# A change to a kernel

A Trainium2 kernel in raw Bass. Each change is traced through the code before it is run; then its result is given, and at the end why.

## The inputs

The reference program's inputs, by name, type and shape:

~~~text
L0_attn_x: float32 [16, 1024, 256]
L0_attn_W_qkv: float32 [256, 768]
L0_attn_b_qkv: float32 [768]
L0_attn_W_proj: float32 [256, 256]
L0_attn_b_proj: float32 [256]
L0_ffn_W_r: float32 [256, 256]
L0_ffn_W_k: float32 [256, 256]
L0_ffn_W_v: float32 [256, 256]
L0_ffn_mu_r: float32 [256]
L0_ffn_mu_k: float32 [256]
~~~

## The kernel

This version passes the check below. Parts that the changes do not touch are left out, as marked.

~~~python
from contextlib import ExitStack
import numpy as np
import concourse.bass as bass
import concourse.mybir as mybir
F32 = mybir.dt.float32
BF16 = mybir.dt.bfloat16
ALU = mybir.AluOpType
ACT = mybir.ActivationFunctionType
P = 128
B, T, C = 16, 1024, 256
H, HS = 16, 16
EPS = 1e-5
CC = C // P
TT = T // P
CH = 256
CT = CH // P
NCH = T // CH
G = 4
NG = H // G
QC = 512
NQC = T // QC
KQ = QC // P
TERMS_Q = (0, 0, 0, 1, 1, 2)
TERMS_K = (0, 1, 2, 0, 1, 0)
NT = len(TERMS_Q)
KR = NT * HS
NP = 3
VW = HS + 1
# ... lines 29 to 31 left out
NS, NM, ND = 2, 3, 2
XR = 3
RS = 3
TICKS = [(qc, kb) for qc in range(NQC) for kb in range(KQ * (qc + 1))]
NTK = len(TICKS)
GSLOTS = NTK * G
BSLOTS = NG * GSLOTS
PV_AT = 2
MAX_ORDER = [i for k in range(TT // 2) for i in (TT - 1 - k, k)]
UNITS = [(i, j, piece) for i in MAX_ORDER for j in range(G) for piece in range(i // KQ + 1)]
NU = len(UNITS)
LEAD = 11
# ... lines 44 to 51 stand in the diff
        self.steps = {}
        self.order = []
        self.ffn = [(0, c, 0) for c in range(NCH)]
        for b in range(nb):
# ... lines 56 to 65 stand in the diff
            if b == self.nb - 1:
# ... lines 67 to 78 stand in the diff
            t = self.release(b, c, second)
            i = b * NCH + c
# ... lines 81 to 93 stand in the diff
            s("PE", "f_V", p, 4, t, ("f_R", p, 0), ("f_relu", p, 3))
            s("DVE", "f_u", p, 0.7, t, ("f_V", p, 1), ("f_tanh", p, 2))
            s("POOL", "f_xadd", p, 1.2, t, ("f_u", p, 2))
            if second:
                s("SP", "store", i, 1, t, ("f_xadd", p, 2))
                if b + XR < nb:
                    s("SP", "load", i + XR * NCH, 1, t, ("store", i, 5))
# ... lines 101 to 131 stand in the diff
            s("ACT", "m_copy", n, 0.3, at - LEAD + 2, ("m_T", n, 1))
            s("SP", "m_rows", n, 1, at - LEAD + 2, ("m_copy", n, 1))
            for qc in range(NQC):
                k = NQC * n + qc
                done = at + G * sum(KQ * (q + 1) for q in range(qc + 1)) + PV_AT
                s("ACT", "y_copy", k, 0.6, done + 1, ("y_mul", k - 1, 1))
                s("SP", "y_out", k, 1, done + 1, ("y_copy", k, 1))
                s("DVE", "y_recip", k, 0.3, done + 1, ("y_out", k, 4))
                s("SP", "y_back", k, 1, done + 1, ("y_recip", k, 1), ("y_mul", k - 1, 1))
                s("DVE", "y_shuf", k, 0.8, done + 1, ("y_back", k, 4))
                before = (b - 1) * NCH + 2 * qc + 1 if n % NG == 0 else -1
                s("POOL", "y_mul", k, 1.3, done + 1, ("y_shuf", k, 2), ("p_P", before, 1))
# ... lines 144 to 163 stand in the diff
                todo.sort(reverse=True)
# ... lines 165 to 171 stand in the diff
            for e in self.RATE:
                boost = 2.5 if slot < MAX_FROM or slot >= self.nb * BSLOTS else 1.7 if slot < 0 else 1.0
# ... lines 174 to 192 stand in the diff
                        left -= amount
                        credit[e] -= amount
                        if left <= 0:
                            self.slots[current] = slot
                            todo -= 1
                            current = None
# ... lines 199 to 226 stand in the diff
                    todo -= 1
            slot += 1
            assert slot < self.nb * BSLOTS + 2000, [k for k in self.steps if k not in self.slots][:20]
        self.end = slot
        for n in range(self.nb * NG):
            assert self.slots[f"rows{NT - 1}", n] + 6 <= n * GSLOTS + MAX_FROM, ("rows", n)
# ... lines 233 to 240 left out
class Once:
    def __init__(self, eng):
        self.eng, self.past = eng, {}
    def wait_ge(self, sem, value):
        if value > self.past.get(sem.name, 0):
            self.past[sem.name] = value
            self.eng.wait_ge(sem, value)
def macaron(nc, x, w_r, w_k, w_v, mu_r, mu_k, w_qk, b_qk, w_vv, b_v, w_p, b_p, rope_c, rope_s, out, nb=B):
    plan = Plan(nb)
    n_groups = nb * NG
    n_ticks = n_groups * NTK
    ctx = ExitStack()
    with ctx:
        def sb(name, shape, dt=F32):
            return ctx.enter_context(nc.sbuf_tensor(name, shape, dt))
# ... lines 256 to 265 stand in the diff
        ast_sb = sb("ast_sb", [P, CT, 6])
        fmv_sb = sb("fmv_sb", [P, 2, CT, 2])
        amv_sb = sb("amv_sb", [P, CT, 2])
        frs_sb = sb("frs_sb", [P, 2, CT])
# ... lines 270 to 277 stand in the diff
        pt_sb = sb("pt_sb", [P, 2, G, QC])
        yt_sb = sb("yt_sb", [P, QC])
        den_sb = sb("den_sb", [P, 2, G * QC // P])
        rden_sb = sb("rden_sb", [P, QC])
        yn_sb = sb("yn_sb", [P, NG, T])
        mx_sb = sb("mx_sb", [P, 2, 2, G * TT])
# ... lines 284 to 289 left out
        wqk_sb = sb("wqk_sb", [P, CC, 2 * C])
        wvv_sb = sb("wvv_sb", [P, CC, C])
# ... lines 292 to 294 left out
        bqk_sb = sb("bqk_sb", [P, 4])
# ... lines 296 to 304 left out
        ps_d = ctx.enter_context(nc.psum_tensor("ps_d", [P, ND, QC], F32))
        consts_ffn = sem("consts_ffn")
        consts = sem("consts")
        zeroed = sem("zeroed")
        set_pool = sem("set_pool")
        set_dve = sem("set_dve")
        x_in = [[sem(f"x_in{r}_{c}") for c in range(NCH)] for r in range(XR)]
        x_out = [[sem(f"x_out{r}_{c}") for c in range(NCH)] for r in range(XR)]
        made = [sem(f"made{d}") for d in range(ND)]
        taken = [sem(f"taken{d}") for d in range(ND)]
        f_stat, f_mean, f_eps, f_rstd, f_xt = sem("f_stat"), sem("f_mean"), sem("f_eps"), sem("f_rstd"), sem("f_xt")
# ... lines 316 to 324 stand in the diff
        max_made, max_taken, m_part = sem("max_made"), sem("max_taken"), sem("m_part")
        y_taken, y_recip, y_shuf, y_mul = sem("y_taken"), sem("y_recip"), sem("y_shuf"), sem("y_mul")
        den_out = [sem("den_out0"), sem("den_out1")]
        den_in = [sem("den_in0"), sem("den_in1")]
        def made_by(name, i):
            return made[plan.bank[name, i]], plan.nth[name, i] + 1
        def taken_from(name, i):
            return taken[plan.bank[name, i]], plan.nth[name, i] + 1
        def halves(n):
            return slice(n * CH, (n + 1) * CH)
        def product_of(name, i):
# ... lines 336 to 341 stand in the diff
            return x_in[b % XR][c], 16 * (b // XR + 1)
        def rows_ready(n):
            return rows_in[n % RS], 16 * 2 * NT * (n // RS + 1)
        def mrows_ready(n):
            return mrows_in[n % RS], 16 * (n // RS + 1)
# ... lines 347 to 357 left out
            u = slot - MAX_FROM
            return u if 0 <= u < n_groups * NU else None
        def piece_of(u):
            n, m = divmod(u, NU)
            i, j, piece = UNITS[m]
# ... lines 363 to 369 stand in the diff
        @block.sync
        def _(eng):
            sp = Once(eng)
            def load(b, c):
                src = x[b].rearrange("(t p) c -> p t c", p=P)[:, c * CT:(c + 1) * CT, :]
                sp.wait_ge(x_out[b % XR][c], 16 * (b // XR))
                eng.dma_start(x_chunk(b, c), src).then_inc(x_in[b % XR][c], 16)
            def chunked(w):
                return w.rearrange("(c p) n -> p c n", p=P)
            for c in range(NCH):
                load(0, c)
                if c == 0:
                    for dst, src in ((wr_sb[:, :, :], chunked(w_r)), (wk_sb[:, :, :], chunked(w_k)),
                                     (wv_sb[:, :, :], chunked(w_v)), (mur_sb[:, :], mu_r), (muk_sb[:, :], mu_k)):
                        eng.dma_start(dst, src).then_inc(consts_ffn, 16)
            for dst, src in ((wqk_sb[:, :, :], chunked(w_qk)), (wvv_sb[:, :, :], chunked(w_vv)), (bqk_sb[:, :], b_qk),
                             (bv_sb[:, :], b_v.broadcast_to([P, C])), (cos_sb[:, :], rope_c), (sin_sb[:, :], rope_s)):
                eng.dma_start(dst, src).then_inc(consts, 16)
            sp.wait_ge(zeroed, 1)
            for h in range(H):
                g, j = divmod(h, G)
                eng.dma_start(wp_sb[32 * j:32 * j + HS, g, :], w_p[h * HS:(h + 1) * HS, :]).then_inc(consts, 16)
            eng.dma_start(wp_sb[HS:HS + 1, 0, :], b_p).then_inc(consts, 16)
# ... lines 393 to 395 left out
            for slot in slots:
                for name, i in plan.at["SP"].get(slot, ()):
                    if name == "store":
                        b, c = divmod(i, NCH)
                        dst = out[b].rearrange("(t p) c -> p t c", p=P)[:, c * CT:(c + 1) * CT, :]
                        sp.wait_ge(f_xadd, plan.ffn_at[b, c, 1] + 1)
# ... lines 402 to 424 stand in the diff
                                      mt_sb[0:NP * G * TT, i % 2, :]).then_inc(mrows_in[i % RS], 16)
                    elif name == "y_out":
                        sp.wait_ge(y_taken, i + 1)
                        eng.dma_start(den_sb[:, i % 2, :], yt_sb[HS:HS + 32 * (G - 1) + 1:32, :]).then_inc(den_out[i % 2], 16)
                    elif name == "y_back":
                        sp.wait_ge(y_recip, i + 1)
                        sp.wait_ge(y_mul, i)
                        eng.dma_start(rden_sb[0:32 * (G - 1) + 1:32, :], den_sb[:, i % 2, :]).then_inc(den_in[i % 2], 16)
            for b in range(max(0, nb - XR), nb):
                for c in range(NCH):
                    sp.wait_ge(x_out[b % XR][c], 16 * (b // XR + 1))
        @block.tensor
        def _(eng):
# ... lines 438 to 441 left out
            def score(slot):
                n, k, qc, kb, q0, width = tick_of(slot)
                j = slot % G
                pe.wait_ge(*rows_ready(n))
                pe.wait_ge(*mrows_ready(n))
                pe.wait_ge(exped, slot - NS + 1)
                eng.matmul(ps_s[:, slot % NS, 0:width], kr_sb[0:KR + NP, n % RS, j, kb * P:(kb + 1) * P],
                           qr_sb[0:KR + NP, n % RS, j, q0:q0 + width], start=True, stop=True).then_inc(scored, 1)
# ... lines 450 to 455 left out
            def pv(tick):
# ... lines 457 to 462 left out
                pe.wait_ge(*taken_from("a_V", b * NCH + kb // CT))
# ... lines 464 to 470 left out
            def transposes(dst, src):
                for cc in range(CC):
                    for t in range(CT):
                        last = eng.transpose(dst[:, cc * CH + t * P:cc * CH + (t + 1) * P],
                                             src[:, t, cc * P:(cc + 1) * P], id_sb[:, :])
                return last
            def dense(name, i, u):
                d = plan.bank[name, i]
                if u == 0:
                    pe.wait_ge(taken[d], plan.nth[name, i])
                ps = ps_d[:, d, :]
                h, cc = divmod(u, CC)
# ... lines 483 to 493 stand in the diff
                    eng.transpose(ps[:, 0:P // 2].bitcast(BF16)[0:NP * G * TT, :],
                                  mp_sb[:, i % 2, :, :].rearrange("p i n -> p (i n)"), idb_sb[:, :]).then_inc(made[d], 1)
                    return
                if name == "p_P":
                    t, g = divmod(u, NG)
                    b, c = divmod(i, NCH)
                    pe.wait_ge(y_mul, NQC * (b * NG + NG - 1) + c // 2 + 1)
                    mm = eng.matmul(ps[:, halves(t)], yn_sb[:, g, (c * CT + t) * P:(c * CT + t + 1) * P], wp_sb[:, g, :],
                                    start=(g == 0), stop=(g == NG - 1))
                    if u == CT * NG - 1:
                        mm.then_inc(made[d], 1)
                    return
                if name == "f_K":
                    pe.wait_ge(f_xk, i + 1)
                    mm = eng.matmul(ps[:, rows], wk_sb[:, cc, cols], ka_sb[:, i % 2, cc, :], start=(cc == 0), stop=(cc == CC - 1))
                elif name == "f_R":
                    pe.wait_ge(f_xr, i + 1)
                    mm = eng.matmul(ps[:, rows], dif_sb[:, i % 2, cc, cols], wr_sb[:, cc, :], start=(cc == 0), stop=(cc == CC - 1))
# ... lines 512 to 525 stand in the diff
                if 0 <= slot < n_ticks * G:
                    score(slot)
                for name, i, u in plan.at["PE"].get(slot, ()):
                    dense(name, i, u)
                if unit_of(slot) is not None:
# ... lines 531 to 534 left out
        def _(eng):
# ... lines 536 to 544 left out
            def dense(name, i):
                if name == "f_xn":
                    d = plan.bank["f_T", i]
                    act.wait_ge(*made_by("f_T", i))
                    act.wait_ge(f_xr, i - 1)
                    act.wait_ge(f_carry, i)
                    eng.activation(fxn_sb[:, i % 2, :, 1:CH + 1], two(ps_d[:, d, :]), ACT.Copy).then_inc(taken[d], 1)
                elif name == "f_relu":
                    d = plan.bank["f_K", i]
                    act.wait_ge(*made_by("f_K", i))
                    eng.activation(ka_sb[:, i % 2, :, :], two(ps_d[:, d, :]), ACT.Relu).then_inc(taken[d], 1)
                    act.wait_ge(*taken_from("f_K", i))
                    eng.activation(ka_sb[:, i % 2, :, :], ka_sb[:, i % 2, :, :], ACT.Square).then_inc(f_square, 1)
                elif name == "f_tanh":
                    d = plan.bank["f_R", i]
                    act.wait_ge(*made_by("f_R", i))
                    eng.activation(dif_sb[:, i % 2, :, :], two(ps_d[:, d, :]), ACT.Tanh, scale=0.5).then_inc(taken[d], 1)
# ... lines 562 to 595 stand in the diff
                    act.wait_ge(*made_by("m_T", i))
                    if i > 1:
                        act.wait_ge(*mrows_ready(i - 2))
                    eng.activation(mt_sb[0:rows, i % 2, :], ps_d[:, d, 0:P // 2].bitcast(BF16)[0:rows, :], ACT.Copy).then_inc(taken[d], 1)
                elif name == "y_copy":
# ... lines 601 to 603 left out
                    eng.activation(yt_sb[:, :], ps_y[:, :], ACT.Copy).then_inc(y_taken, 1)
# ... lines 605 to 610 left out
        def _(eng):
# ... lines 612 to 614 left out
            eng.tensor_scalar(wv_sb[:, :, :], wv_sb[:, :, :], 0.25, None, ALU.mult).then_inc(set_dve, 1)
# ... lines 616 to 623 left out
                                         mx_sb[:, n % 2, piece, j * TT + i:j * TT + i + 1]).then_inc(max_taken, 1)
            def dense(name, i):
                if name == "f_stats":
                    b, c, second = plan.ffn[i]
                    if second:
# ... lines 629 to 634 stand in the diff
                    dve.wait_ge(f_rstd, i - 1)
                    for t in range(CT):
                        eng.bn_aggr(fmv_sb[:, i % 2, t, :], fst_sb[:, t, :]).then_inc(f_mean, 1)
                elif name == "f_xt":
# ... lines 639 to 648 stand in the diff
                    dve.wait_ge(f_dif, i + 1)
                    if i > 1:
                        dve.wait_ge(*made_by("f_V", i - 2))
                    for cc in range(CC):
                        mixed = eng.scalar_tensor_tensor(out=ka_sb[:, i % 2, cc, :], in0=dif_sb[:, i % 2, cc, :],
                                                         scalar=muk_sb[:, cc:cc + 1], in1=fxn_sb[:, i % 2, cc, 0:CH],
                                                         op0=ALU.mult, op1=ALU.add)
                    mixed.then_inc(f_xk, 1)
                elif name == "f_xr":
                    dve.wait_ge(f_xk, i + 1)
# ... lines 659 to 663 left out
                elif name == "f_u":
                    dve.wait_ge(*taken_from("f_R", i))
                    dve.wait_ge(*made_by("f_V", i))
                    eng.scalar_tensor_tensor(out=dif_sb[:, i % 2, :, :], in0=dif_sb[:, i % 2, :, :], scalar=1.0,
                                             in1=two(product_of("f_V", i)), op0=ALU.add,
                                             op1=ALU.mult).then_inc(taken[plan.bank["f_V", i]], 1)
# ... lines 670 to 675 stand in the diff
                    dve.wait_ge(a_rstd, i)
                    for t in range(CT):
                        eng.bn_aggr(amv_sb[:, t, :], ast_sb[:, t, :]).then_inc(a_mean, 1)
                elif name == "a_xt":
# ... lines 680 to 701 stand in the diff
                    dve.wait_ge(*made_by("a_V", i))
                    dve.wait_ge(pved, (b - 1) * NG * NTK)
                    for t in range(CT):
                        dst = v_sb[:, b % 2, c * CT + t, 0:H * VW].rearrange("p (h w) -> p h w", w=VW)[:, :, 0:HS]
                        v = eng.tensor_tensor(dst, ps_d[:, d, halves(t)].rearrange("p (h d) -> p h d", d=HS),
                                              bv_sb[:, :].rearrange("p (h d) -> p h d", d=HS), ALU.add)
                    v.then_inc(taken[d], 1)
                elif name == "xp":
                    b, c = divmod(i, NCH)
                    dve.wait_ge(*made_by("p_P", i))
                    eng.tensor_tensor(x_chunk(b, c), x_chunk(b, c), two(product_of("p_P", i)), ALU.add).then_inc(taken[plan.bank["p_P", i]], 1)
                elif name == "m_fin":
# ... lines 714 to 718 left out
                    if i > 1:
                        dve.wait_ge(*made_by("m_T", i - 2))
                    eng.tensor_scalar(hi, mx_sb[:, i % 2, 0, :], -1.0, None, ALU.mult).then_inc(m_part, 1)
                    dve.wait_ge(m_part, 5 * i + 2)
                    eng.scalar_tensor_tensor(out=mres_sb[:, :], in0=mx_sb[:, i % 2, 0, :], scalar=-1.0, in1=hi,
                                             op0=ALU.mult, op1=ALU.subtract).then_inc(m_part, 1)
# ... lines 725 to 727 left out
                    eng.tensor_tensor(lo, mres_sb[:, :], mid, ALU.subtract).then_inc(m_part, 1)
# ... lines 729 to 740 left out
        def _(eng):
# ... lines 742 to 765 left out
            def dense(name, i):
                if name == "f_rstd":
                    pool.wait_ge(f_mean, CT * (i + 1))
                    pool.wait_ge(f_xt, i - 1)
                    eng.tensor_scalar(frs_sb[:, i % 2, :], fmv_sb[:, i % 2, :, 1], EPS, None, ALU.add).then_inc(f_eps, 1)
                    pool.wait_ge(f_eps, i + 1)
                    eng.tensor_tensor(frs_sb[:, i % 2, :], frs_sb[:, i % 2, :], mhalf_sb[:, :], ALU.pow).then_inc(f_rstd, 1)
                elif name == "f_dif":
                    b, c, second = plan.ffn[i]
                    first = fxn_sb[:, i % 2, :, 0:1]
                    pool.wait_ge(*taken_from("f_T", i))
                    if c == 0:
                        eng.memset(first, 0.0).then_inc(f_carry, 1)
                    else:
                        eng.tensor_copy(first, fxn_sb[:, (i + 1) % 2, :, CH:CH + 1]).then_inc(f_carry, 1)
                    pool.wait_ge(f_carry, i + 1)
                    pool.wait_ge(f_xadd, i - 1)
                    eng.tensor_tensor(dif_sb[:, i % 2, :, :], fxn_sb[:, i % 2, :, 1:CH + 1], fxn_sb[:, i % 2, :, 0:CH],
                                      ALU.subtract).then_inc(f_dif, 1)
                elif name == "f_xadd":
                    b, c, second = plan.ffn[i]
                    pool.wait_ge(*taken_from("f_V", i))
                    eng.tensor_tensor(x_chunk(b, c), x_chunk(b, c), dif_sb[:, i % 2, :, :], ALU.add).then_inc(f_xadd, 1)
                elif name == "a_rstd":
                    pool.wait_ge(a_mean, CT * (i + 1))
                    pool.wait_ge(a_xt, i)
# ... lines 792 to 813 stand in the diff
                    pool.wait_ge(y_shuf, i + 1)
                    if g == 0 and b > 0:
                        pool.wait_ge(*made_by("p_P", (b - 1) * NCH + 2 * qc))
                        pool.wait_ge(*made_by("p_P", (b - 1) * NCH + 2 * qc + 1))
                    eng.tensor_tensor(yn_sb[:, g, qc * QC:(qc + 1) * QC], yt_sb[:, :], rden_sb[:, :], ALU.mult).then_inc(y_mul, 1)
# ... lines 819 to 823 left out
def rope_tables():
# ... lines 825 to 828 left out
    cos, sin = np.cos(ang).T, np.sin(ang).T
    signed = np.stack([-sin, sin])
    cos = np.broadcast_to(cos[None, None, :, None, :], (2, 2, HS // 2, G, T))
    signed = np.broadcast_to(signed[None, :, :, None, :], (2, 2, HS // 2, G, T))
    return (np.ascontiguousarray(cos.reshape(P, T), dtype=np.float32),
            np.ascontiguousarray(signed.reshape(P, T), dtype=np.float32))
# ... lines 835 to 861 left out
~~~

## The check

Each version is built for the chip and then run in the instruction-level simulator with its race detector on. The run must end, and the outputs must be finite and agree with the reference within bounds. A version can fail by a data race, a semaphore race, a deadlock, NaN or inf, wrong values, a read of memory that it has not written, or a refusal by the build. The simulator fills memory that was never written with NaN and refuses most reads of bytes that still belong to an earlier tile. The race detector takes semaphore waits and drains, with what follows from them, as order. Queue order serves between TensorE's matmuls and transposes, except in the row-tile case below; on another engine it does not order a compute instruction's write after an earlier compute instruction's read, whatever the distance. It also counts as data races, when nothing orders them, two engines on one PSUM bank and 32-partition quadrant, reads included; two matmuls from different row tiles of one tiling mode into one bank and quadrant; and two Pool instructions in which different Q7 cores both read or both write the same 16 partitions, the cores being counted from each operand's start partition. A wait on an engine's compute instruction covers its earlier compute instructions. Most reads of SBUF or PSUM bytes last written under another tensor's name are refused, padding included.

## Change 1, to the kernel above

~~~diff
--- before.py
+++ after.py
@@ -44,8 +44,9 @@
 MAX_FROM = -(NU + LEAD)
 FIRST = -176
 class Plan:
-    RATE = {"PE": 1.4, "ACT": 0.62, "DVE": 0.65, "POOL": 0.9, "SP": 1.4}
-    AHEAD = {"PE": 3.2, "ACT": 1.2, "DVE": 1.2, "POOL": 1.2, "SP": 1.4}
+    RATE = {"PE": 1.25, "ACT": 0.5, "DVE": 0.6, "POOL": 0.85, "SP": 1.4}
+    AHEAD = {"PE": 1.5, "ACT": 0.6, "DVE": 0.6, "POOL": 0.8, "SP": 1.4}
+    EARLY = 16
     def __init__(self, nb):
         self.nb = nb
         self.slots = {}
@@ -56,10 +57,14 @@
             self.ffn += [(b + 1, c, 0) for c in range(NCH) if b + 1 < nb] + [(b - 1, c, 1) for c in range(NCH) if b > 0]
         self.ffn += [(nb - 1, c, 1) for c in range(NCH)]
         self.ffn_at = {k: p for p, k in enumerate(self.ffn)}
-        self.bank, self.nth = {}, {}
+        self.bank, self.nth, self.xt_before = {}, {}, {}
         self.place()
     def step(self, engine, name, i, cost, start, *after):
-        self.steps[name, i] = [engine, cost, start, [(n, k, lag) for n, k, lag in after if k >= 0]]
+        turn = 0 if name[0] in "my" else 1 if name[:4] == "rows" else 2
+        early = start - self.EARLY if turn == 2 else start
+        if name == "a_bv":
+            early = max(early, (i // NCH - 1) * BSLOTS + PV_AT + 1)
+        self.steps[name, i] = [engine, cost, (turn, start), early, [(n, k, lag) for n, k, lag in after if k >= 0]]
     def release(self, b, c, second):
         at = b * BSLOTS
         if second:
@@ -67,12 +72,12 @@
                 return at + 160 + 8 * c
             if b == self.nb - 2:
                 return at + BSLOTS + 16 + 24 * c
-            return at + BSLOTS + 84 + 21 * c
+            return at + BSLOTS + 92 + 25 * c
         if b == 0:
             return FIRST + 5 * c
         if b == 1:
             return -60 + 20 * c
-        return at - BSLOTS - 22 + 12 * c
+        return at - BSLOTS - 20 + 15 * c
     def describe(self):
         nb, s = self.nb, self.step
         for p, (b, c, second) in enumerate(self.ffn):
@@ -81,13 +86,13 @@
             came = ("xp", i, 2) if second else ("load", i, 8 if b else 0)
             s("DVE", "f_stats", p, 1.0, t, came, ("f_rstd", p - 2, 1), ("f_stats", p - 1, 0))
             s("POOL", "f_rstd", p, 0.9, t, ("f_stats", p, 2), ("f_xt", p - 2, 1))
-            s("DVE", "f_xt", p, 0.9, t, ("f_rstd", p, 2), ("f_T", p - 1, 1))
-            s("PE", "f_T", p, 0.5, t, ("f_xt", p, 2))
+            s("DVE", "f_xt", p, 0.9, t, ("f_rstd", p, 2))
+            s("PE", "f_T", p, 0.5, t, ("f_xt", p, 3))
             s("ACT", "f_xn", p, 0.6, t, ("f_T", p, 1), ("f_xr", p - 2, 1), ("f_dif", p - 1, 1))
             s("POOL", "f_dif", p, 1.2, t, ("f_xn", p, 2), ("f_R", p - 2, 1), ("f_xadd", p - 2, 1))
             s("DVE", "f_xk", p, 1.0, t, ("f_dif", p, 2), ("f_V", p - 2, 1))
             s("DVE", "f_xr", p, 1.0, t, ("f_xk", p, 0))
-            s("PE", "f_K", p, 4, t, ("f_xk", p, 2))
+            s("PE", "f_K", p, 4, t, ("f_xk", p, 3))
             s("ACT", "f_relu", p, 1.2, t, ("f_K", p, 1))
             s("PE", "f_R", p, 4, t, ("f_K", p, 0), ("f_xr", p, 2))
             s("ACT", "f_tanh", p, 0.6, t, ("f_R", p, 1))
@@ -101,31 +106,33 @@
         for b in range(nb):
             for c in range(NCH):
                 i = b * NCH + c
-                t = FIRST + 24 + 8 * c if b == 0 else (b - 1) * BSLOTS + 20 + 14 * c
+                t = FIRST + 24 + 6 * c if b == 0 else (b - 1) * BSLOTS + 2 + 16 * c
                 s("DVE", "a_stats", i, 1.0, t, ("f_xadd", self.ffn_at[b, c, 0], 2), ("a_rstd", i - 1, 1))
                 s("POOL", "a_rstd", i, 0.9, t, ("a_stats", i, 2), ("a_xt", i - 1, 1))
-                s("DVE", "a_xt", i, 0.9, t, ("a_rstd", i, 2), ("a_T", i - 1, 1))
-                s("PE", "a_T", i, 0.5, t, ("a_xt", i, 2))
-                s("ACT", "a_xn", i, 0.6, t, ("a_T", i, 1), ("a_V", i - 2, 1), ("a_q", i - 2, 1), ("a_k", i - 2, 1))
-                for n, m in ("qk", "kq"):
-                    s("PE", "a_" + n, i, 4, t, ("a_xn", i, 2), ("a_low" + n, i - 1, 0))
-                    s("ACT", "a_bias" + n, i, 0.95, t, ("a_" + n, i, 1), ("a_low" + n, i - 1, 1))
-                    s("SP", "a_swap" + n, i, 3.2, t, ("a_bias" + n, i, 1), ("a_add" + n, i - 1, 1))
-                    s("POOL", "a_cos" + n, i, 1.3, t, ("a_swap" + n, i, 3))
-                    s("DVE", "a_sin" + n, i, 0.8, t, ("a_swap" + n, i, 4))
-                    s("DVE", "a_add" + n, i, 0.9, t, ("a_cos" + n, i, 2), ("a_sin" + n, i, 0))
-                    s("ACT", "a_hi" + n, i, 0.65, t, ("a_add" + n, i, 2), (f"rows{NT - 1}", NG * b - 1, 7))
-                    s("POOL", "a_rest" + n, i, 1.2, t, ("a_hi" + n, i, 1))
-                    s("ACT", "a_mid" + n, i, 0.65, t, ("a_rest" + n, i, 2))
-                    s("POOL", "a_low" + n, i, 1.2, t, ("a_mid" + n, i, 1))
+                s("DVE", "a_xt", i, 0.9, t, ("a_rstd", i, 2))
+                s("PE", "a_T", i, 0.5, t, ("a_xt", i, 3))
+                s("ACT", "a_xn", i, 0.6, t, ("a_T", i, 1), ("a_V", i - NCH, 1), ("r_QK", (b - 1) * 2 * NCH + NCH + c, 1))
                 s("PE", "a_V", i, 4, t, ("a_xn", i, 2))
                 s("DVE", "a_bv", i, 0.85, t, ("a_V", i, 1))
-                self.steps["a_bv", i][2] = max(t, (b - 1) * BSLOTS + PV_AT + 1)
+            for pair in range(2):
+                for c in range(NCH):
+                    i = (2 * b + pair) * NCH + c
+                    t = FIRST + 32 + 6 * c + 24 * pair if b == 0 else (b - 1) * BSLOTS + (104 + 22 * c if pair else 8 + 16 * c)
+                    s("PE", "r_QK", i, 4, t, ("a_xn", b * NCH + c, 2))
+                    s("ACT", "r_bias", i, 0.95, t, ("r_QK", i, 1), ("r_low", i - 2, 1))
+                    s("SP", "r_swap", i, 3.2, t, ("r_bias", i, 1), ("r_add", i - 1, 1))
+                    s("POOL", "r_cos", i, 1.3, t, ("r_swap", i, 4))
+                    s("DVE", "r_sin", i, 0.8, t, ("r_swap", i, 5))
+                    s("DVE", "r_add", i, 0.9, t, ("r_cos", i, 2), ("r_sin", i, 0))
+                    s("ACT", "r_hi", i, 0.65, t, ("r_add", i, 2), (f"rows{NT - 1}", NG * (b - 1) + 2 * pair + 1, 7))
+                    s("POOL", "r_rest", i, 1.2, t, ("r_hi", i, 2))
+                    s("ACT", "r_mid", i, 0.65, t, ("r_rest", i, 2))
+                    s("POOL", "r_low", i, 1.2, t, ("r_mid", i, 2))
         for n in range(nb * NG):
             at, b = n * GSLOTS, n // NG
-            last = b * NCH + NCH - 1
+            last = (2 * b + n % NG // 2) * NCH + NCH - 1
             for t in range(NT):
-                s("SP", f"rows{t}", n, 1.6, max(FIRST, at - 2 * GSLOTS + 1), ("a_lowq", last, 2), ("a_lowk", last, 2),
+                s("SP", f"rows{t}", n, 1.6, max(FIRST, at - 2 * GSLOTS + 1), ("r_low", last, 2),
                   (f"rows{t - 1}", n if t else -1, 0))
             s("DVE", "m_fin", n, 1.5, at - LEAD + 1)
             s("PE", "m_T", n, 0.5, at - LEAD + 2, ("m_fin", n, 2))
@@ -144,20 +151,27 @@
         for b in range(nb):
             for c in range(NCH):
                 i = b * NCH + c
-                t = (b + 1) * BSLOTS - 14 + 4 * c
+                t = (b + 1) * BSLOTS - 24 + 4 * c + 16 * (c // 2)
                 s("PE", "p_P", i, 8, t, ("y_mul", NQC * (b * NG + NG - 1) + c // 2, 3))
                 s("DVE", "xp", i, 0.7, t, ("p_P", i, 1))
         for i in range(min(nb, XR) * NCH):
             self.slots["load", i] = FIRST - 20
             self.steps.pop(("load", i), None)
-    READER = {"f_T": "f_xn", "f_K": "f_relu", "f_R": "f_tanh", "f_V": "f_u", "a_T": "a_xn", "a_q": "a_biasq",
-              "a_k": "a_biask", "a_V": "a_bv", "p_P": "xp", "m_T": "m_copy"}
+    READER = {"f_T": "f_xn", "f_K": "f_relu", "f_R": "f_tanh", "f_V": "f_u", "a_T": "a_xn", "r_QK": "r_bias",
+              "a_V": "a_bv", "p_P": "xp", "m_T": "m_copy"}
+    def can_make(self, name, i, slot):
+        _, _, _, early, after = self.steps[name, i]
+        _, _, _, early_too, after_too = self.steps[self.READER[name], i]
+        return early <= slot and early_too <= slot + 4 and self.ready(slot, after) and self.ready(
+            slot + 3, [x for x in after_too if x[0] not in (name, "f_tanh")])
+    def T_OF(self, key):
+        return key[0][:2] + "T", key[1]
     def ready(self, slot, after):
         return all(k in self.slots and self.slots[k] + lag <= slot for k, lag in (((n, i), lag) for n, i, lag in after))
     def place(self):
         self.describe()
         chains = {}
-        for (name, i), (engine, cost, start, after) in self.steps.items():
+        for (name, i), (engine, *_) in self.steps.items():
             chains.setdefault(engine, {}).setdefault(name, []).append(i)
         for names in chains.values():
             for todo in names.values():
@@ -165,7 +179,7 @@
         credit = dict.fromkeys(self.RATE, 0.0)
         held = [None] * ND
         uses = [0] * ND
-        bank, current, left = 0, None, 0.0
+        current, left, xt = None, 0.0, None
         self.at = {e: {} for e in self.RATE}
         slot, todo = FIRST, len(self.steps)
         while todo:
@@ -174,19 +188,20 @@
                 credit[e] = min(credit[e] + self.RATE[e] * boost, self.AHEAD[e] * boost)
                 mine = self.at[e].setdefault(slot, [])
                 while credit[e] > 0:
-                    line = chains["PE"]["m_T"]
-                    if e == "PE" and line and self.ready(slot, self.steps["m_T", line[-1]][3]) \
-                            and (held[bank] is None or self.slots.get(held[bank], slot) < slot):
-                        key = "m_T", line.pop()
-                        mine.append((*key, 0))
-                        self.slots[key] = slot
-                        held[bank] = "m_copy", key[1]
-                        self.bank[key], self.nth[key] = bank, uses[bank]
-                        uses[bank] += 1
-                        bank = (bank + 1) % ND
-                        credit[e] -= self.steps[key][1]
-                        todo -= 1
-                        continue
+                    free = [d for d in range(ND) if (held[d] is None or self.slots.get(held[d], slot) < slot)
+                            and (current is None or self.bank[current] != d)]
+                    if e == "PE" and free:
+                        first = [n for n in ("m_T", "f_T", "a_T") if chains[e][n] and self.can_make(n, chains[e][n][-1], slot)]
+                        if first:
+                            key = first[0], chains[e][first[0]].pop()
+                            mine.append((*key, 0))
+                            self.slots[key] = slot
+                            held[free[0]] = self.READER[key[0]], key[1]
+                            self.bank[key], self.nth[key] = free[0], uses[free[0]]
+                            uses[free[0]] += 1
+                            credit[e] -= self.steps[key][1]
+                            todo -= 1
+                            continue
                     if e == "PE" and current is not None:
                         amount = min(1.0, left)
                         mine.append((*current, int(self.steps[current][1] - left)))
@@ -199,28 +214,32 @@
                         continue
                     best = None
                     for name, line in chains.get(e, {}).items():
-                        if not line or name == "m_T":
+                        if not line or name[1:] == "_T":
                             continue
-                        _, cost, start, after = self.steps[name, line[-1]]
-                        if start > slot or not self.ready(slot, after):
+                        _, cost, rank, early, after = self.steps[name, line[-1]]
+                        if early > slot or not self.ready(slot, after):
                             continue
-                        turn = 0 if name[0] in "my" else 1 if name[:4] == "rows" else 2
-                        if best is None or (turn, start, line[-1]) < best[0]:
-                            best = (turn, start, line[-1]), name, line
+                        if name[2:] == "xt" and xt is not None and self.slots.get(self.T_OF(xt), slot) >= slot:
+                            continue
+                        if e == "PE" and not self.can_make(name, line[-1], slot):
+                            continue
+                        if best is None or (rank, line[-1]) < best[0]:
+                            best = (rank, line[-1]), name, line
                     if best is None:
                         break
                     _, name, line = best
                     if e == "PE":
-                        if held[bank] is not None and self.slots.get(held[bank], slot) >= slot:
+                        if not free:
                             break
                         current = name, line.pop()
                         left = self.steps[current][1]
-                        held[bank] = self.READER[name], current[1]
-                        self.bank[current], self.nth[current] = bank, uses[bank]
-                        uses[bank] += 1
-                        bank = (bank + 1) % ND
+                        held[free[0]] = self.READER[name], current[1]
+                        self.bank[current], self.nth[current] = free[0], uses[free[0]]
+                        uses[free[0]] += 1
                         continue
                     key = name, line.pop()
+                    if name[2:] == "xt":
+                        self.xt_before[key], xt = xt, key
                     mine.append(key)
                     self.slots[key] = slot
                     credit[e] -= self.steps[key][1]
@@ -256,10 +275,9 @@
         def sem(name):
             return ctx.enter_context(nc.semaphore(name))
         x_sb = sb("x_sb", [P, XR, TT, C])
-        fxt_sb = sb("fxt_sb", [P, CT, C])
-        axt_sb = sb("axt_sb", [P, CT, C])
+        xt_sb = sb("xt_sb", [P, CT, C])
         fxn_sb = sb("fxn_sb", [P, 2, CC, CH + 1])
-        axn_sb = sb("axn_sb", [P, 2, CC, CH])
+        axn_sb = sb("axn_sb", [P, NCH, CC, CH])
         dif_sb = sb("dif_sb", [P, 2, CC, CH])
         ka_sb = sb("ka_sb", [P, 2, CC, CH])
         fst_sb = sb("fst_sb", [P, CT, 6])
@@ -270,8 +288,8 @@
         ars_sb = sb("ars_sb", [P, CT])
         mhalf_sb = sb("mhalf_sb", [P, CT])
         qb_sb = sb("qb_sb", [P, 2, 2, CH])
-        sw_sb = sb("sw_sb", [P, 2, 2, CH])
-        part_sb = sb("part_sb", [P, NP, 4, T], BF16)
+        sw_sb = sb("sw_sb", [P, 2, CH])
+        part_sb = sb("part_sb", [P, NP, 2, 2, T], BF16)
         v_sb = sb("v_sb", [P, 2, TT, H * VW + VPAD])
         qr_sb = sb("qr_sb", [P, RS, G, T], BF16)
         kr_sb = sb("kr_sb", [P, RS, G, T], BF16)
@@ -316,9 +334,8 @@
         f_carry, f_dif, f_xk, f_xr, f_square = sem("f_carry"), sem("f_dif"), sem("f_xk"), sem("f_xr"), sem("f_square")
         f_xadd = sem("f_xadd")
         a_stat, a_mean, a_eps, a_rstd, a_xt = sem("a_stat"), sem("a_mean"), sem("a_eps"), sem("a_rstd"), sem("a_xt")
-        swapped, a_cos, a_sin, a_add, a_high, a_rest, a_mid, a_low = (
-            {n: sem(f"{what}_{n}") for n in "qk"}
-            for what in ("swapped", "a_cos", "a_sin", "a_add", "a_high", "a_rest", "a_mid", "a_low"))
+        swapped, r_cos, r_sin, r_add = sem("swapped"), sem("r_cos"), sem("r_sin"), sem("r_add")
+        r_high, r_rest, r_mid, r_low = sem("r_high"), sem("r_rest"), sem("r_mid"), sem("r_low")
         rows_in = [sem(f"rows_in{r}") for r in range(RS)]
         mrows_in = [sem(f"mrows_in{r}") for r in range(RS)]
         scored, exped, selected, pved = sem("scored"), sem("exped"), sem("selected"), sem("pved")
@@ -336,6 +353,11 @@
             return ps_d[:, plan.bank[name, i], :]
         def two(ap):
             return ap.rearrange("p (t n) -> p t n", t=CT)
+        def rope_of(i):
+            return i // (2 * NCH), i // NCH % 2, i % NCH
+        def parts_of(i, k):
+            b, pair, c = rope_of(i)
+            return part_sb[:, k, pair, :, halves(c)]
         def x_chunk(b, c):
             return x_sb[:, b % XR, c * CT:(c + 1) * CT, :]
         def x_loaded(b, c):
@@ -363,7 +385,6 @@
             width = min(QC, (i + 1) * P - piece * QC)
             return n, i, j, piece, width, piece * QC + width == (i + 1) * P
         slots = range(FIRST, plan.end)
-        PQ = {"q": 0, "k": 1}
         N_SET_POOL, N_SET_DVE = 9 + RS, 2
         N_FFN, N_CONST = 16 * 5, 16 * (6 + H + 1)
         block = ctx.enter_context(nc.Block())
@@ -402,23 +423,21 @@
                         eng.dma_start(dst, x_chunk(b, c)).then_inc(x_out[b % XR][c], 16)
                     elif name == "load":
                         load(*divmod(i, NCH))
-                    elif name in ("a_swapq", "a_swapk"):
-                        n = name[-1]
-                        sp.wait_ge(*taken_from("a_" + n, i))
-                        sp.wait_ge(a_add[n], i)
+                    elif name == "r_swap":
+                        sp.wait_ge(*taken_from("r_QK", i))
+                        sp.wait_ge(r_add, i)
                         for q in range(4):
-                            eng.dma_start(sw_sb[32 * q:32 * q + 32, PQ[n], :, :],
-                                          qb_sb[32 * (q ^ 1):32 * (q ^ 1) + 32, PQ[n], :, :]).then_inc(swapped[n], 16)
+                            eng.dma_start(sw_sb[32 * q:32 * q + 32, :, :],
+                                          qb_sb[32 * (q ^ 1):32 * (q ^ 1) + 32, i % 2, :, :]).then_inc(swapped, 16)
                     elif name[:4] == "rows":
                         b, g = divmod(i, NG)
                         ring, m, base = i % RS, g // 2, 64 * (g % 2)
-                        sp.wait_ge(a_low["q"], NCH * (b + 1))
-                        sp.wait_ge(a_low["k"], NCH * (b + 1))
+                        sp.wait_ge(r_low, (2 * b + m + 1) * NCH)
                         sp.wait_ge(scored, GSLOTS * (i - RS + 1))
                         t = int(name[4:])
-                        for dst, tile, part in ((kr_sb, 2 + m, TERMS_K[t]), (qr_sb, m, TERMS_Q[t])):
+                        for dst, n, part in ((kr_sb, 1, TERMS_K[t]), (qr_sb, 0, TERMS_Q[t])):
                             eng.dma_start(dst[t * HS:(t + 1) * HS, ring, :, :],
-                                          part_sb[base:base + 64, part, tile, :]).then_inc(rows_in[ring], 16)
+                                          part_sb[base:base + 64, part, m, n, :]).then_inc(rows_in[ring], 16)
                     elif name == "m_rows":
                         sp.wait_ge(*taken_from("m_T", i))
                         eng.dma_start(qr_sb[KR:KR + NP, i % RS, :, :].rearrange("o j (i q) -> o (j i) q", q=P),
@@ -483,11 +502,11 @@
                 cols, rows = slice(h * P, (h + 1) * P), halves(h)
                 if name == "f_T":
                     pe.wait_ge(f_xt, i + 1)
-                    transposes(ps, fxt_sb).then_inc(made[d], 1)
+                    transposes(ps, xt_sb).then_inc(made[d], 1)
                     return
                 if name == "a_T":
                     pe.wait_ge(a_xt, i + 1)
-                    transposes(ps, axt_sb).then_inc(made[d], 1)
+                    transposes(ps, xt_sb).then_inc(made[d], 1)
                     return
                 if name == "m_T":
                     pe.wait_ge(m_part, 5 * (i + 1))
@@ -512,14 +531,15 @@
                 elif name == "f_V":
                     pe.wait_ge(f_square, i + 1)
                     mm = eng.matmul(ps[:, rows], ka_sb[:, i % 2, cc, cols], wv_sb[:, cc, :], start=(cc == 0), stop=(cc == CC - 1))
-                elif name in ("a_q", "a_k"):
+                elif name == "r_QK":
+                    b, pair, c = rope_of(i)
                     pe.wait_ge(consts, N_CONST)
-                    pe.wait_ge(*taken_from("a_T", i))
-                    w0 = (2 * PQ[name[-1]] + h) * P
-                    mm = eng.matmul(ps[:, rows], wqk_sb[:, cc, w0:w0 + P], axn_sb[:, i % 2, cc, :], start=(cc == 0), stop=(cc == CC - 1))
+                    pe.wait_ge(*taken_from("a_T", b * NCH + c))
+                    w0 = (2 * h + pair) * P
+                    mm = eng.matmul(ps[:, rows], wqk_sb[:, cc, w0:w0 + P], axn_sb[:, c, cc, :], start=(cc == 0), stop=(cc == CC - 1))
                 else:
                     pe.wait_ge(*taken_from("a_T", i))
-                    mm = eng.matmul(ps[:, rows], axn_sb[:, i % 2, cc, cols], wvv_sb[:, cc, :], start=(cc == 0), stop=(cc == CC - 1))
+                    mm = eng.matmul(ps[:, rows], axn_sb[:, i % NCH, cc, cols], wvv_sb[:, cc, :], start=(cc == 0), stop=(cc == CC - 1))
                 if u == CC * CT - 1:
                     mm.then_inc(made[d], 1)
             for slot in slots:
@@ -562,34 +582,30 @@
                 elif name == "a_xn":
                     d = plan.bank["a_T", i]
                     act.wait_ge(*made_by("a_T", i))
-                    if i > 1:
-                        for n in ("a_q", "a_k", "a_V"):
-                            act.wait_ge(*made_by(n, i - 2))
-                    eng.activation(axn_sb[:, i % 2, :, :], two(ps_d[:, d, :]), ACT.Copy).then_inc(taken[d], 1)
-                elif name in ("a_biasq", "a_biask"):
-                    n = name[-1]
-                    d = plan.bank["a_" + n, i]
+                    if i >= NCH:
+                        act.wait_ge(*made_by("a_V", i - NCH))
+                        act.wait_ge(*made_by("r_QK", (2 * (i // NCH) - 1) * NCH + i % NCH))
+                    eng.activation(axn_sb[:, i % NCH, :, :], two(ps_d[:, d, :]), ACT.Copy).then_inc(taken[d], 1)
+                elif name == "r_bias":
+                    b, pair, c = rope_of(i)
+                    d = plan.bank["r_QK", i]
                     act.wait_ge(consts, N_CONST)
-                    act.wait_ge(*made_by("a_" + n, i))
-                    act.wait_ge(a_low[n], i)
-                    for m in range(2):
-                        w = 2 * PQ[n] + m
-                        biased = eng.activation(qb_sb[:, PQ[n], m, :], ps_d[:, d, halves(m)], ACT.Identity, bias=bqk_sb[:, w:w + 1])
+                    act.wait_ge(*made_by("r_QK", i))
+                    act.wait_ge(r_low, i - 1)
+                    for n in range(2):
+                        w = 2 * n + pair
+                        biased = eng.activation(qb_sb[:, i % 2, n, :], ps_d[:, d, halves(n)], ACT.Identity, bias=bqk_sb[:, w:w + 1])
                     biased.then_inc(taken[d], 1)
-                elif name in ("a_hiq", "a_hik"):
-                    n = name[-1]
-                    b, c = divmod(i, NCH)
-                    act.wait_ge(a_add[n], i + 1)
+                elif name == "r_hi":
+                    b, pair, c = rope_of(i)
+                    act.wait_ge(r_add, i + 1)
                     if b > 0:
-                        act.wait_ge(*rows_ready(NG * b - 3))
-                        act.wait_ge(*rows_ready(NG * b - 2))
-                        act.wait_ge(*rows_ready(NG * b - 1))
-                    eng.activation(part_sb[:, 0, 2 * PQ[n]:2 * PQ[n] + 2, halves(c)], qb_sb[:, PQ[n], :, :], ACT.Copy).then_inc(a_high[n], 1)
-                elif name in ("a_midq", "a_midk"):
-                    n = name[-1]
-                    c = i % NCH
-                    act.wait_ge(a_rest[n], i + 1)
-                    eng.activation(part_sb[:, 1, 2 * PQ[n]:2 * PQ[n] + 2, halves(c)], qb_sb[:, PQ[n], :, :], ACT.Copy).then_inc(a_mid[n], 1)
+                        act.wait_ge(*rows_ready(NG * (b - 1) + 2 * pair))
+                        act.wait_ge(*rows_ready(NG * (b - 1) + 2 * pair + 1))
+                    eng.activation(parts_of(i, 0), qb_sb[:, i % 2, :, :], ACT.Copy).then_inc(r_high, 1)
+                elif name == "r_mid":
+                    act.wait_ge(r_rest, i + 1)
+                    eng.activation(parts_of(i, 1), qb_sb[:, i % 2, :, :], ACT.Copy).then_inc(r_mid, 1)
                 elif name == "m_copy":
                     d = plan.bank["m_T", i]
                     rows = NP * G * TT
@@ -629,6 +645,7 @@
                         dve.wait_ge(*taken_from("p_P", b * NCH + c))
                     else:
                         dve.wait_ge(*x_loaded(b, c))
+                    dve.wait_ge(f_mean, CT * i)
                     for t in range(CT):
                         eng.bn_stats(fst_sb[:, t, :], x_sb[:, b % XR, c * CT + t, :]).then_inc(f_stat, 1)
                     dve.wait_ge(f_stat, CT * (i + 1))
@@ -639,10 +656,10 @@
                     b, c, second = plan.ffn[i]
                     dve.wait_ge(f_rstd, i + 1)
                     dve.wait_ge(f_mean, CT * (i + 1))
-                    if i > 0:
-                        dve.wait_ge(*made_by("f_T", i - 1))
+                    if plan.xt_before[name, i]:
+                        dve.wait_ge(*made_by(*plan.T_OF(plan.xt_before[name, i])))
                     for t in range(CT):
-                        normed = eng.tensor_scalar(fxt_sb[:, t, :], x_sb[:, b % XR, c * CT + t, :], fmv_sb[:, i % 2, t, 0:1],
+                        normed = eng.tensor_scalar(xt_sb[:, t, :], x_sb[:, b % XR, c * CT + t, :], fmv_sb[:, i % 2, t, 0:1],
                                                    frs_sb[:, i % 2, t:t + 1], ALU.subtract, ALU.mult)
                     normed.then_inc(f_xt, 1)
                 elif name == "f_xk":
@@ -670,6 +687,7 @@
                 elif name == "a_stats":
                     b, c = divmod(i, NCH)
                     dve.wait_ge(f_xadd, plan.ffn_at[b, c, 0] + 1)
+                    dve.wait_ge(a_mean, CT * i)
                     for t in range(CT):
                         eng.bn_stats(ast_sb[:, t, :], x_sb[:, b % XR, c * CT + t, :]).then_inc(a_stat, 1)
                     dve.wait_ge(a_stat, CT * (i + 1))
@@ -680,22 +698,20 @@
                     b, c = divmod(i, NCH)
                     dve.wait_ge(a_rstd, i + 1)
                     dve.wait_ge(a_mean, CT * (i + 1))
-                    if i > 0:
-                        dve.wait_ge(*made_by("a_T", i - 1))
+                    if plan.xt_before[name, i]:
+                        dve.wait_ge(*made_by(*plan.T_OF(plan.xt_before[name, i])))
                     for t in range(CT):
-                        normed = eng.tensor_scalar(axt_sb[:, t, :], x_sb[:, b % XR, c * CT + t, :], amv_sb[:, t, 0:1],
+                        normed = eng.tensor_scalar(xt_sb[:, t, :], x_sb[:, b % XR, c * CT + t, :], amv_sb[:, t, 0:1],
                                                    ars_sb[:, t:t + 1], ALU.subtract, ALU.mult)
                     normed.then_inc(a_xt, 1)
-                elif name in ("a_sinq", "a_sink"):
-                    n = name[-1]
+                elif name == "r_sin":
                     sin = sin_sb[:, halves(i % NCH)].rearrange("p (o n) -> p o n", o=1).broadcast_to([P, 2, CH])
-                    dve.wait_ge(swapped[n], 64 * (i + 1))
-                    eng.tensor_tensor(sw_sb[:, PQ[n], :, :], sw_sb[:, PQ[n], :, :], sin, ALU.mult).then_inc(a_sin[n], 1)
-                elif name in ("a_addq", "a_addk"):
-                    n = name[-1]
-                    dve.wait_ge(a_cos[n], i + 1)
-                    dve.wait_ge(a_sin[n], i + 1)
-                    eng.tensor_tensor(qb_sb[:, PQ[n], :, :], qb_sb[:, PQ[n], :, :], sw_sb[:, PQ[n], :, :], ALU.add).then_inc(a_add[n], 1)
+                    dve.wait_ge(swapped, 64 * (i + 1))
+                    eng.tensor_tensor(sw_sb[:, :, :], sw_sb[:, :, :], sin, ALU.mult).then_inc(r_sin, 1)
+                elif name == "r_add":
+                    dve.wait_ge(r_cos, i + 1)
+                    dve.wait_ge(r_sin, i + 1)
+                    eng.tensor_tensor(qb_sb[:, i % 2, :, :], qb_sb[:, i % 2, :, :], sw_sb[:, :, :], ALU.add).then_inc(r_add, 1)
                 elif name == "a_bv":
                     b, c = divmod(i, NCH)
                     d = plan.bank["a_V", i]
@@ -792,22 +808,16 @@
                     eng.tensor_scalar(ars_sb[:, :], amv_sb[:, :, 1], EPS, None, ALU.add).then_inc(a_eps, 1)
                     pool.wait_ge(a_eps, i + 1)
                     eng.tensor_tensor(ars_sb[:, :], ars_sb[:, :], mhalf_sb[:, :], ALU.pow).then_inc(a_rstd, 1)
-                elif name in ("a_cosq", "a_cosk"):
-                    n = name[-1]
+                elif name == "r_cos":
                     cos = cos_sb[:, halves(i % NCH)].rearrange("p (o n) -> p o n", o=1).broadcast_to([P, 2, CH])
-                    pool.wait_ge(swapped[n], 64 * (i + 1))
-                    eng.tensor_tensor(qb_sb[:, PQ[n], :, :], qb_sb[:, PQ[n], :, :], cos, ALU.mult).then_inc(a_cos[n], 1)
-                elif name in ("a_restq", "a_restk"):
-                    n = name[-1]
-                    pool.wait_ge(a_high[n], i + 1)
-                    eng.tensor_tensor(qb_sb[:, PQ[n], :, :], qb_sb[:, PQ[n], :, :],
-                                      part_sb[:, 0, 2 * PQ[n]:2 * PQ[n] + 2, halves(i % NCH)], ALU.subtract).then_inc(a_rest[n], 1)
-                elif name in ("a_lowq", "a_lowk"):
-                    n = name[-1]
-                    c = i % NCH
-                    pool.wait_ge(a_mid[n], i + 1)
-                    eng.tensor_tensor(part_sb[:, 2, 2 * PQ[n]:2 * PQ[n] + 2, halves(c)], qb_sb[:, PQ[n], :, :],
-                                      part_sb[:, 1, 2 * PQ[n]:2 * PQ[n] + 2, halves(c)], ALU.subtract).then_inc(a_low[n], 1)
+                    pool.wait_ge(swapped, 64 * (i + 1))
+                    eng.tensor_tensor(qb_sb[:, i % 2, :, :], qb_sb[:, i % 2, :, :], cos, ALU.mult).then_inc(r_cos, 1)
+                elif name == "r_rest":
+                    pool.wait_ge(r_high, i + 1)
+                    eng.tensor_tensor(qb_sb[:, i % 2, :, :], qb_sb[:, i % 2, :, :], parts_of(i, 0), ALU.subtract).then_inc(r_rest, 1)
+                elif name == "r_low":
+                    pool.wait_ge(r_mid, i + 1)
+                    eng.tensor_tensor(parts_of(i, 2), qb_sb[:, i % 2, :, :], parts_of(i, 1), ALU.subtract).then_inc(r_low, 1)
                 elif name == "y_mul":
                     n, qc = divmod(i, NQC)
                     b, g = divmod(n, NG)
~~~

### Trace

1. The diff, in order.
- RATE and AHEAD shrink and EARLY = 16 appears.
- `step` stores a rank and an `early` slot. Releases move.
- The lags of f_T and f_K grow, and f_xt loses its f_T predecessor.
- The a_q/a_k chains become one `r_*` chain of 2*NCH items per batch.
- p_P starts move. READER changes, and `can_make` and `T_OF` are new.
- `place` picks free banks of ps_d and records `xt_before`.
- fxt_sb and axt_sb become xt_sb. axn_sb becomes NCH deep, sw_sb a single buffer, and part_sb is indexed [k, pair, n].
- The semaphores swapped and r_* are now single.
- SP, PE, ACT, DVE and POOL bodies follow, with new waits on f_mean and a_mean in the stats.

2. Space. axn_sb goes from 4096 to 8192 bytes per partition (+4096). One xt_sb replaces two 2048-byte buffers (-2048). sw_sb goes from 4096 to 2048 (-2048). part_sb and qb_sb are unchanged. The net is 0.

3. Is xt_sb overwritten before its transpose? f_xt and a_xt wait `made_by(*plan.T_OF(plan.xt_before[name, i]))`, and the planner refuses an xt until the previous T has an earlier slot. f_T waits `f_xt, i + 1`. The shared buffer is covered in both directions.

4. Banks. A bank is free only when its reader's slot is earlier and `current` does not hold it. Several T steps may interrupt a dense step, each in another bank. nth comes from `uses`, and each bank's users are strictly sequential, so made and taken count correctly. The T steps enter `dense` with u = 0 and wait `taken[d]`. This closes.

5. The rope chain.
- qb_sb[i % 2]: r_bias waits `r_low, i - 1`, so item i-2 is finished. r_cos waits for all 64 of the swap, so the DMA has read qb_sb.
- sw_sb: r_swap waits `r_add, i`. r_add i-1 had waited for both r_cos and r_sin, which had waited for 64*i, so increments of two swaps never mix on `swapped`.
- r_add, r_hi, r_rest, r_mid and r_low each wait for their predecessor.
- part_sb at b = 1, pair 0: r_hi waits for rows 0 and 1. At pair 1 it waits for rows 2 and 3. These are the groups with that m.
- For b = 15, m = 1, rows wait `r_low` at 32*4 = 128, the full count.
- Weight columns (2h+pair)*P and bias w = 2n+pair match the old 2*PQ+m. The matmul operands remain in SBUF, output one bank, and Pool touches only SBUF.

6. axn_sb, with i = 4: a_xn waits for a_V 0 and for r_QK (2*1-1)*4+0 = 4, which is pair 1, chunk 0, batch 0. Pair 0's item 0 is earlier in PE order. This closes for the middle and last batches too.

7. fmv_sb has two slots, i % 2. Does f_stats i remain behind f_xt i-2, which reads the same slot? Before bn_aggr the body waits `f_mean`, `f_stat` and `f_rstd, i - 1`, and on no `f_xt`. The plan gives f_stats p the predecessors `("f_rstd", p - 2, 1)` and `("f_stats", p - 1, 0)`, while f_xt p-2 has `("f_rstd", p - 2, 2)`. Nothing names f_xt p-2, so the queue order depends on release times. In the old plan f_stats 2 could not begin before FIRST+10, well after f_xt 0.

8. Planner by hand. NU = 4*(4*1+4*2) = 48, MAX_FROM = -59, so the boost at -176 is 2.5. DVE gains 0.6*2.5 = 1.5 per slot, cap 1.5. POOL is capped at 2.0. Releases of chunks 0 to 3 are FIRST, +5, +10, +15, so `early` is FIRST-16, -11, -6, -1. All are open at once. Loads sit at FIRST-20 with lag 0.
- Slot FIRST: DVE places f_stats 0 (credit 0.5) and f_stats 1 (credit -0.5).
- FIRST+1: DVE has nothing ready, since f_stats 2 needs f_rstd 0.
- FIRST+2: DVE has nothing. POOL, visited after DVE, places f_rstd 0 and f_rstd 1.
- FIRST+3: DVE has 1.5. f_stats 2 is ready (f_rstd 0 + 1). f_xt 0 needs f_rstd 0 + 2 = FIRST+4 and is not. f_stats 2 is placed, credit 0.5. f_stats 3 is ready through f_rstd 1 + 1 and is placed too.
- FIRST+4: f_xt 0 becomes possible.
The DVE queue is f_stats 0, 1, 2, 3, then f_xt 0.

9. What runs. f_stats 2 waits f_mean >= 4, then f_rstd >= 1, which Pool supplies without f_xt (f_rstd 0 waits f_xt at -1). Its bn_aggr writes `fmv_sb[:, 0, t, :]` with chunk 2's mean and variance. f_stats 3 overwrites slot 1. f_xt 0 then subtracts `fmv_sb[:, 0, t, 0:1]`, now chunk 2's mean, and multiplies by frs_sb slot 0, still chunk 0's rstd. Chunk 1 similarly gets chunk 3's mean. The first two chunks of batch 0 are normalised wrongly.

10. Is this also an unordered access? f_stats 3 begins with `dve.wait_ge(f_mean, CT * i)` = 6, so both bn_aggr of chunk 2 are complete before f_xt 0. For f_xt 1, the wait on made for f_T 0 follows f_xt 0, which covers chunk 3's earlier bn_aggr. f_rstd 0 and 1 read their variances before the overwrites, by the f_rstd waits. These misplaced reads are ordered and finite, merely of the wrong token's mean. The deadlock question closes too: f_rstd 2 waits f_xt >= 1, which comes.

11. The attention side has the same shape: amv_sb is single, a_stats i follows a_rstd i-1 by one slot and a_xt i-1 by none. An inversion there would leave a_xt i-1 without a wait for the later a_mean, an unordered read after write. It needs f_xadd of chunk i placed in a narrow window. In later batches a_stats are released 16 slots apart, so only backlog could cause it. It stays possible, not shown.

12. Weighing. The new f_mean and a_mean waits close the reuse of fst_sb and ast_sb. The certain fault is step 8's order, fixed by the plan for any number of batches: wrong means reach the normalised x, then tanh, attention and the output. Per-token means of 256 values differ enough to matter against fp32-grade bounds. A race through amv_sb is the second candidate. The forecast is finite wrong values.

Verdict before the run: it gives wrong values (chance of passing: 6 in 100).

### Result

The version failed with a data race.

~~~text
RaceCondition: Single-core race (core 0)
READ(wvv_sb) without proper synchronization with prior op WRITE(wvv_sb) that updates consts to 32, but this READ only waited on consts >= 0. The prior op is SDMA packets on HWDGE queue of SP (qSPDynamicHW) engines 0,1,2,3,4,5,6,7,8,9,10,11,12,13,14,15 (#10 on engine 0).
Prior Instruction I-62 :  SP DMACopy out=[dt.float32@wvv_sb_set:[[512, 128], [256, 2], [1, 256]]] in=[dt.float32@w_vv_set:[[256, 128], [32768, 2], [1, 256]]] queue=qSPDynamicHW mode=Copy oob_is_err=True cce_op=AluOpType.bypass single_packet=False ant_dge_precooked=True  update:S[consts]+=16
Current Instruction I-2832 :  PE Matmult wait:S[taken0]>=10 out=[dt.float32@ps_d_set:[[1024, 128], [1, 256]]] in=[dt.float32@wvv_sb_set:[[512, 128], [1, 256]], dt.float32@axn_sb_set:[[2048, 128], [1, 128]]] start_tensor_calc=True stop_tensor_calc=False tile_size=(128, 128) tile_position=(0, 0) 
~~~

## Trying a fix

The message's READ is a PE Matmult on axn_sb and wvv_sb, an a_V product. It waited on taken0 >= 10 but only on consts >= 0; the prior op is the SP load of wvv_sb, which brings consts to 32. Before the change, a_q and a_k waited for N_CONST ahead of a_V. Now only r_QK waits, and `place` may put a_V first, so its branch inherits nothing. It needs its own consts wait; placed there, it also covers bv_sb for a_bv through made. A different fault behind it is found in steps 7 to 9: f_stats may overtake f_xt on fmv_sb. a_stats has the same slip on amv_sb (step 11). Here both get the reader of the mean as plan predecessor and a wait before bn_aggr.

~~~diff
--- before.py
+++ after.py
@@ -85,5 +85,5 @@
             i = b * NCH + c
             came = ("xp", i, 2) if second else ("load", i, 8 if b else 0)
-            s("DVE", "f_stats", p, 1.0, t, came, ("f_rstd", p - 2, 1), ("f_stats", p - 1, 0))
+            s("DVE", "f_stats", p, 1.0, t, came, ("f_rstd", p - 2, 1), ("f_stats", p - 1, 0), ("f_xt", p - 2, 0))
             s("POOL", "f_rstd", p, 0.9, t, ("f_stats", p, 2), ("f_xt", p - 2, 1))
             s("DVE", "f_xt", p, 0.9, t, ("f_rstd", p, 2))
@@ -108,5 +108,5 @@
                 i = b * NCH + c
                 t = FIRST + 24 + 6 * c if b == 0 else (b - 1) * BSLOTS + 2 + 16 * c
-                s("DVE", "a_stats", i, 1.0, t, ("f_xadd", self.ffn_at[b, c, 0], 2), ("a_rstd", i - 1, 1))
+                s("DVE", "a_stats", i, 1.0, t, ("f_xadd", self.ffn_at[b, c, 0], 2), ("a_rstd", i - 1, 1), ("a_xt", i - 1, 0))
                 s("POOL", "a_rstd", i, 0.9, t, ("a_stats", i, 2), ("a_xt", i - 1, 1))
                 s("DVE", "a_xt", i, 0.9, t, ("a_rstd", i, 2))
@@ -539,4 +539,5 @@
                     mm = eng.matmul(ps[:, rows], wqk_sb[:, cc, w0:w0 + P], axn_sb[:, c, cc, :], start=(cc == 0), stop=(cc == CC - 1))
                 else:
+                    pe.wait_ge(consts, N_CONST)
                     pe.wait_ge(*taken_from("a_T", i))
                     mm = eng.matmul(ps[:, rows], axn_sb[:, i % NCH, cc, cols], wvv_sb[:, cc, :], start=(cc == 0), stop=(cc == CC - 1))
@@ -651,4 +652,5 @@
                     dve.wait_ge(f_stat, CT * (i + 1))
                     dve.wait_ge(f_rstd, i - 1)
+                    dve.wait_ge(f_xt, i - 1)
                     for t in range(CT):
                         eng.bn_aggr(fmv_sb[:, i % 2, t, :], fst_sb[:, t, :]).then_inc(f_mean, 1)
@@ -693,4 +695,5 @@
                     dve.wait_ge(a_stat, CT * (i + 1))
                     dve.wait_ge(a_rstd, i)
+                    dve.wait_ge(a_xt, i)
                     for t in range(CT):
                         eng.bn_aggr(amv_sb[:, t, :], ast_sb[:, t, :]).then_inc(a_mean, 1)
~~~

The consts wait puts every a_V after the wvv_sb load. The f_xt wait at i - 1 counts items 0 to i - 2, and the a_xt wait at i counts items 0 to i - 1. The predecessors place those items earlier in the DVE queue, so neither wait can block on later work. No memory is added. The plan shifts slightly and could miss its rows assertion, and another race may have been hidden; a pass is still more likely. Chance of passing: 70 in 100.

The patched version passed the check.

The run confirms the added `consts` wait, which cures the fault (not run on a chip). No run tested the `f_stats`/`f_xt` and `a_stats`/`a_xt` hunks alone, so their need for the check is not proven. They keep those stats from overtaking the earlier normalisation, an overlap given up; a deeper `fmv_sb` ring is another place to mend. "Now only r_QK waits" holds on PE: `r_bias` waits on ACT.

## Why change 1 failed

The rule behind the message is that a DMA write has to be ordered before a later read, here through a wait on its semaphore `consts`, made directly or inherited; this read had neither. Before the change `a_q`, `a_k` and `a_V` shared one start; `a_q` was registered first, and the strict comparison kept it first.

Now `a_V` 0 has start FIRST+24 = -152, while `r_QK` 0 has FIRST+32 = -144. Both need `("a_xn", 0, 2)`, so the rank `(turn, start)` puts `a_V` 0 first.

A chip is exposed too: the Trainium skill's DMA page says that only the full completion count shows that data has landed. No chip run shows whether the load would be finished by then.

The trace in hindsight. No step visited the PE `else` branch for its constants. Step 5 checked weight columns and bias but not who waits for the weights, and step 6 covered `axn_sb` only. The diff shows `pe.wait_ge(consts, N_CONST)` on PE in `r_QK` alone, and starts FIRST+32 against FIRST+24, with `a_V` 0 ranked first. That was enough to point to the race; PE's opening lines 438 to 441 are left out, and the message shows that no wait on `consts` came from there.

Steps 8 and 9 recount the same on the printed plan: `f_stats` 2 and 3 precede `f_xt` 0, so chunk 2's mean replaces chunk 0's. Step 12 went too far in stating that the means "differ enough to matter against fp32-grade bounds": no bounds are printed, and the first run stopped at the race. The patched version changes that order and the waits together, so its pass does not settle whether the error would exceed the bounds.

Step 11's `amv_sb` race stays possible and not shown; no run reported it.

To carry over. When a change splits or re-ranks steps on one queue, check for each step which earlier step used to perform a wait that it relies on, such as one on constant loads, and whether that step still comes first or the step now waits itself.
